# A change to a kernel

A Trainium2 kernel in Tile for eight cores. Each change is traced through the code before it is run; then its result is given, and at the end why.

## The inputs

From the reference program:

~~~python
kernel_name = 'mk_adaln_d1_jaxref_r4_faec64'
~~~

The reference program's inputs, by name, type and shape, before any split over the cores:

~~~text
L0_attn_x: bfloat16 [4, 1024, 1024]
L0_attn_wq_w: bfloat16 [1024, 1024]
L0_attn_wq_b: bfloat16 [1024]
L0_attn_wk_w: bfloat16 [1024, 256]
L0_attn_wk_b: bfloat16 [256]
L0_attn_wv_w: bfloat16 [1024, 256]
L0_attn_wv_b: bfloat16 [256]
L0_attn_wo_w: bfloat16 [1024, 1024]
L0_attn_wo_b: bfloat16 [1024]
L0_ffn_router_w: bfloat16 [4, 1024]
L0_ffn_A: bfloat16 [4, 16, 1024]
L0_ffn_B: bfloat16 [4, 1024, 16]
L0_c: bfloat16 [4, 1024]
L0_wmod: bfloat16 [1024, 6144]
~~~

## The kernel

This version passes the check below.

~~~python
import contextlib
import math
import numpy as np
import concourse.bass as bass
import concourse.tile as tile
from concourse import mybir
from concourse.libnrt import PhysicalAddress, get_dma_mask_from_physical, logical_to_physical_core_id
F32 = mybir.dt.float32
F16 = mybir.dt.float16
BF16 = mybir.dt.bfloat16
ALU = mybir.AluOpType
AF = mybir.ActivationFunctionType
AX = mybir.AxisListType
PSUM = bass.MemoryType.PSUM
EXP_SHIFT = -72.0
CHUNKS = [(0, 256), (256, 128), (384, 128)]
ENGINES_SAME, ENGINES_CROSS = 16, 8
SYNC_DEP = mybir.DependencyInfo(mybir.DependencyClass.Sync, mybir.DependencyReason.DATA)
def input_shard_spec():
    return {"L0_attn_x": (("core_a", "core_b"), "hbm", None)}
def _peer(arm, rank):
    phys = logical_to_physical_core_id(arm.logical - arm.logical % 8 + rank, arm.node_id_4)
    me = int(arm) % 128
    pa = PhysicalAddress.from_phys(phys, node_id=arm.node_id_4)
    mask = get_dma_mask_from_physical(me, phys)
    return {"pid": pa.pnc, "routing_id": pa.rid, "dma_engine_mask": mask}, bin(mask).count("1")
LARGE, SMALL, NONE = range(3)
class Jobs:
    def __init__(self):
        self.queue, self.now, self.held = [], 0, None
    def add(self, name, gen, behind=None, kind=LARGE):
        self.queue.append([name, gen, 0, kind, behind])
    def ready(self, kind):
        return next((j for j in self.queue if j[3] == kind and self.may_run(j)), None)
    def may_run(self, job):
        return job[2] <= self.now and not any(k[0] == job[4] for k in self.queue)
    def advance(self, job):
        try:
            size, wait, held, job[3] = next(job[1])
        except StopIteration:
            size, wait, held = 0.0, 0, False
            self.queue.remove(job)
        job[2] = self.now + wait
        if held:
            self.held = job
        elif self.held is job:
            self.held = None
        return size
    def first_slot(self, credit):
        self.now += 1
        while credit > 0:
            job = self.held or self.ready(LARGE) or self.ready(SMALL)
            if job is None:
                return
            credit -= self.advance(job)
            if self.held is None and job[3] != NONE:
                return
    def second_slot(self):
        if self.held is None and (job := self.ready(SMALL)):
            self.advance(job)
        seen = []
        while job := next((j for j in self.queue if j[3] == NONE and j not in seen), None):
            seen.append(job)
            while job in self.queue and job[3] == NONE and self.may_run(job):
                self.advance(job)
    def finish(self, name):
        while any(j[0] == name for j in self.queue):
            self.advance(self.held or next(j for j in self.queue if j[0] == name))
    def drain(self):
        while self.queue:
            self.now += 1
            for job in list(self.queue):
                if job in self.queue and self.may_run(job):
                    self.advance(job)
                    while self.held:
                        self.advance(job)
def kernel(tc, ins, outs):
    nc = tc.nc
    x, wmod, cin = ins["L0_attn_x"], ins["L0_wmod"], ins["L0_c"]
    wq, wk, wv, wo = (ins["L0_attn_w%s_w" % k] for k in "qkvo")
    bq, bk, bv, bo = (ins["L0_attn_w%s_b" % k] for k in "qkvo")
    router, A, B = ins["L0_ffn_router_w"], ins["L0_ffn_A"], ins["L0_ffn_B"]
    out = outs[0][:, :, :].rearrange("b s d -> (b s) d")
    groups = [list(range(8))]
    pool_only = [mybir.EngineType.Pool]
    in_order = {mybir.EngineType.PE, mybir.EngineType.Activation, mybir.EngineType.DVE}
    pid = nc.partition_id()
    batch = pid // 2
    def after(inst, *earlier):
        for e in earlier:
            tc.add_manual_dep(inst.ins, e.ins.name, SYNC_DEP, reason="keeps the DMA queues free for the exchange")
    with (
        tc.sbuf_pool(name="cst", bufs=1) as cst,
        tc.sbuf_pool(name="wrk", bufs=3) as wrk,
        tc.sbuf_pool(name="ppool", bufs=10) as ppool,
        tc.tile_pool(name="psO", bufs=1, space=PSUM) as psO,
        tc.tile_pool(name="psM", bufs=1, space=PSUM) as psM,
        tc.tile_pool(name="dram", bufs=1, space=bass.MemoryType.DRAM) as dram,
        contextlib.ExitStack() as stack,
    ):
        early_cm = tc.tile_pool(name="psE", bufs=6, space=PSUM)
        psE = early_cm.__enter__()
        nc.scalar.preload_act_table_set("natural_log_exp_and_others")
        csb = cst.tile([32, 128], BF16, name="csb")
        nc.sync.dma_start(csb[:], cin[:, :].rearrange("b (c p) -> (b c) p", p=128))
        ident_d = nc.inline_tensor(np.eye(128, dtype=np.float32))
        identf = cst.tile([128, 128], F32, name="identf")
        nc.scalar.dma_start(identf[:], ident_d[:])
        xs = cst.tile([128, 4, 1024], BF16, name="xs")
        xrows = x[0].rearrange("(t p) d -> p t d", p=128)
        wmA = cst.tile([128, 8, 256], BF16, name="wmA")
        wmB = cst.tile([128, 8, 512], BF16, name="wmB")
        wmv = wmod[:, :].rearrange("(c p) n -> p c n", p=128)
        for t in range(2):
            nc.sync.dma_start(xs[:, t], xrows[:, t])
        nc.sync.dma_start(wmA[:], wmv[:, :, bass.ds(pid * 256, 256)])
        for t in range(2, 4):
            nc.sync.dma_start(xs[:, t], xrows[:, t])
        wks = cst.tile([128, 8, 256], BF16, name="wks")
        nc.sync.dma_start(wks[:], wk[:, :].rearrange("(c p) n -> p c n", p=128))
        brow = cst.tile([10, 128], BF16, name="brow")
        for i in range(2):
            nc.gpsimd.dma_start(
                brow[4 * i : 4 * i + 4, :].rearrange("g (j d) -> g j d", j=4),
                bq[512 * i : 512 * i + 512].rearrange("(j f d) -> f j d", j=4, f=4),
            )
        nc.gpsimd.dma_start(brow[8:10, :], bk[:].rearrange("(g p) -> g p", p=128))
        bvb = cst.tile([128, 256], BF16, name="bvb")
        nc.gpsimd.dma_start(bvb[:], bv[:].unsqueeze(0).to_broadcast([128, 256]))
        mallA = cst.tile([128, 8, 8], F32, name="mallA")
        mallB = cst.tile([128, 8, 16], F32, name="mallB")
        KT = [cst.tile([128, 2, 512], F16, name="KT%d" % k) for k in range(2)]
        V = [[cst.tile([128, 4, 4, 33], F16, name="V%d%d" % (k, i)) for i in range(2)] for k in range(2)]
        land = dram.tile([3, 8, 128, 1024], BF16, name="land")
        last = cst.tile([128, 2, 8, 512], BF16, name="last")
        cc = stack.enter_context(tc.collective(
            replica_groups=groups, sems=11,
            shared_outs=[mallA[:], mallB[:], KT[1][:], V[1][0][:], V[1][1][:], land[:], last[:]],
        ))
        s_mod, s_k, s_v, s_y = cc.sems[0:2], cc.sems[2:4], cc.sems[4:6], cc.sems[6:11]
        stack.enter_context(tc.manual_schedule(engines=in_order))
        epsv = cst.tile([128, 1], F32, name="epsv")
        nc.vector.memset(epsv[:], 1e-5)
        sil = cst.tile([32, 128], F32, name="sil")
        nc.vector.tensor_scalar(sil[:], csb[:], -80.0, -1.0, ALU.max, ALU.mult)
        nc.scalar.activation(sil[:], sil[:], AF.Exp)
        nc.scalar.activation(sil[:], sil[:], AF.Ln, bias=1.0)
        nc.scalar.activation(sil[:], sil[:], AF.Exp, scale=-1.0)
        ident = cst.tile([128, 128], F16, name="ident")
        nc.vector.tensor_copy(ident[:], identf[:])
        identb = cst.tile([128, 128], BF16, name="identb")
        nc.vector.tensor_copy(identb[:], identf[:])
        silh = cst.tile([32, 128], F16, name="silh")
        nc.vector.tensor_mul(silh[:], sil[:], csb[:])
        tp = psM.tile([128, 32], F16, tag="m", name="tp")
        nc.tensor.transpose(tp[:], silh[:], ident[0:32, 0:32])
        silT = cst.tile([128, 4, 8], F16, name="silT")
        modA = cst.tile([128, 16], F32, name="modA")
        modB = cst.tile([128, 32], F32, name="modB")
        def modulation(wm, nb, mall, sem, mod):
            mps = psM.tile([128, nb, 4], F32, tag="m", name="mps")
            for c in range(8):
                for j in range(nb):
                    nc.tensor.matmul(
                        mps[:, j, :], wm[:, c, j * 128 : (j + 1) * 128], silT[:, :, c],
                        start=(c == 0 and j == 0), stop=(c == 7 and j == nb - 1),
                    )
            yield
            mloc = cst.tile([128, nb * 4], F32, name="mloc%d" % nb)
            evacs["mod%d" % nb] = nc.vector.tensor_copy(mloc[:], mps[:].rearrange("p j b -> p (j b)"))
            inc = cc.remote_dma_broadcast_einops(mall[:], mloc[:], remote_sem=sem, repeat="R p f -> S p R f")
            cc.wait_inc(sem, inc, acquire=[mall[:]])
            yield
            nc.vector.tensor_copy(
                mod[:], mall[:].rearrange("p r (j b) -> p (r j) b", b=4)[:, :, bass.ds(batch, 1)].rearrange("p n b -> p (n b)")
            )
            yield
        evacs = {}
        sa, ca = modA[:, 0:8], modA[:, 8:16]
        ga, sb, cb, gb = (modB[:, 8 * v : 8 * v + 8] for v in range(4))
        first_mod = modulation(wmA, 2, mallA, s_mod[0], modA)
        hT = [cst.tile([128, 512], F16, name="hT%d" % c) for c in range(8)]
        xh = cst.tile([128, 4, 1024], F16, name="xh", tag="xh_osb")
        tps = [psE.tile([128, 2, 512], F16, tag="e", name="tps%d" % k) for k in range(4)]
        warm = psO.tile([128, 512], F32, tag="o", name="warm")
        stats = [cst.tile([128, 12], F32, name="st%d" % t) for t in range(4)]
        mvs = [cst.tile([128, 4], F32, name="mv%d" % t) for t in range(4)]
        def ln_stats(t):
            nc.vector.bn_stats(stats[t][:, 0:6], xs[:, t, 0:512])
            nc.vector.bn_stats(stats[t][:, 6:12], xs[:, t, 512:1024])
            nc.vector.bn_aggr(mvs[t][:, 0:2], stats[t][:])
            nc.scalar.activation(mvs[t][:, 2:3], mvs[t][:, 1:2], AF.Ln, bias=epsv[:])
            nc.scalar.activation(mvs[t][:, 2:3], mvs[t][:, 2:3], AF.Exp, scale=-0.5)
        def ln_apply(t, on_act):
            mean, rstd, nmr = mvs[t][:, 0:1], mvs[t][:, 2:3], mvs[t][:, 3:4]
            if on_act:
                nc.vector.scalar_tensor_tensor(nmr, mean, -1.0, rstd, ALU.mult, ALU.mult)
                nc.scalar.activation(xh[:, t], xs[:, t], AF.Identity, bias=nmr, scale=rstd)
            else:
                nc.vector.tensor_scalar(xh[:, t], xs[:, t], mean, rstd, ALU.subtract, ALU.mult)
        def turn(t):
            for c in range(8):
                nc.tensor.transpose(tps[c // 2][:, c % 2, t * 128 : (t + 1) * 128], xh[:, t, c * 128 : (c + 1) * 128], ident[:])
        def warm_up(t, n):
            for k in range(n):
                nc.tensor.matmul(warm[:], identb[:], xs[:, t, 0:512], start=True, stop=True)
        bps = psM.tile([128, 10], BF16, tag="m", name="bps")
        bcol = cst.tile([128, 10], F32, name="bcol")
        ln_stats(0)
        nc.vector.tensor_copy(silT[:].rearrange("p b c -> p (b c)"), tp[:])
        warm_up(0, 5)
        ln_stats(1)
        ln_apply(0, True)
        next(first_mod)
        next(first_mod)
        ln_apply(1, True)
        turn(0)
        ln_stats(2)
        turn(1)
        ln_stats(3)
        ln_apply(2, False)
        warm_up(1, 1)
        nc.tensor.transpose(bps[:], brow[:], identb[0:10, 0:10])
        nc.vector.tensor_copy(bcol[:], bps[:])
        turn(2)
        next(first_mod)
        nc.vector.tensor_scalar_add(ca, ca, 1.0)
        ln_apply(3, False)
        turn(3)
        for c in (0, 2, 1, 3, 4, 6, 5, 7):
            src = tps[c // 2][:, c % 2]
            if c // 2 % 2 == 0:
                nc.vector.tensor_scalar(hT[c][:], src, ca[:, c : c + 1], sa[:, c : c + 1], ALU.mult, ALU.add)
            else:
                nc.scalar.activation(hT[c][:], src, AF.Identity, bias=sa[:, c : c + 1], scale=ca[:, c : c + 1])
        wqs = cst.tile([128, 8, 1024], BF16, name="wqs")
        wqv = wq[:, :].rearrange("(c p) n -> p c n", p=128)
        wvs = cst.tile([128, 8, 256], BF16, name="wvs")
        after(nc.sync.dma_start(wqs[:, :, 0:512], wqv[:, :, 0:512]), evacs["mod2"])
        after(nc.sync.dma_start(wvs[:], wv[:, :].rearrange("(c p) n -> p c n", p=128)), evacs["mod2"])
        for i in range(2):
            nc.gpsimd.memset(V[0][i][:, :, :, 32:33], 1.0)
        QT = cst.tile([128, 8, 512], F16, name="QT")
        wqg = wqs[:].rearrange("p c (i j f d) -> p c i f j d", i=2, j=4, f=4)
        def send_pair(dst, src, sem):
            for arm in tc.SwitchCoreId(pool_only):
                to, n = _peer(arm, (arm.logical % 8) ^ 1)
                assert n == ENGINES_SAME
                cc.remote_dma(dst, src, remote_sem=sem, **to)
            cc.wait_inc(sem, ENGINES_SAME, acquire=[dst])
        def k_proj(i, pool, tag, split=(3,)):
            ps = pool.tile([128, 512], F32, tag=tag, name="kps")
            for n, c in enumerate((0, 2, 1, 3, 4, 6, 5, 7)):
                nc.tensor.matmul(ps[:], wks[:, c, i * 128 : (i + 1) * 128], hT[c][:], start=(n == 0), stop=(n == 7))
                if n in split:
                    yield 4.0, 0, True, LARGE
            for h in range(2):
                dst, src = KT[0][:, i, 256 * h : 256 * h + 256], ps[:, 256 * h : 256 * h + 256]
                if i == 0:
                    nc.scalar.activation(dst, src, AF.Identity, bias=bcol[:, 8:9])
                else:
                    nc.vector.tensor_scalar_add(dst, src, bcol[:, 9:10])
            send_pair(KT[1][:, i], KT[0][:, i], s_k[i])
            yield 4.0, 0, False, NONE
        ordered = {}
        def q_order(g):
            wqp = wrk.tile([128, 8, 128], BF16, name="wqp", tag="wqp", bufs=2)
            nc.vector.tensor_copy(wqp[:].rearrange("p c (j d) -> p c j d", d=32), wqg[:, :, g // 4, g % 4])
            return wqp
        def q_proj(g, pool, tag, split=(3,)):
            wqp = ordered.pop(g) if g in ordered else q_order(g)
            ps = pool.tile([128, 512], F32, tag=tag, name="qps")
            for c in range(8):
                nc.tensor.matmul(ps[:], wqp[:, c], hT[c][:], start=(c == 0), stop=(c == 7))
                if c in split:
                    yield 3.0, 0, True, LARGE
            for h in range(2):
                nc.vector.tensor_scalar_add(QT[:, g, 256 * h : 256 * h + 256], ps[:, 256 * h : 256 * h + 256], bcol[:, g : g + 1])
            if g < 7:
                ordered[g + 1] = q_order(g + 1)
            yield 2.0, 0, False, NONE
        def v_proj(i, pool, tag):
            ps = pool.tile([128, 4, 4, 32], F32, tag=tag, name="vps")
            for t in range(4):
                for c in range(8):
                    nc.tensor.matmul(
                        ps[:, t].rearrange("p j d -> p (j d)"), hT[c][:, t * 128 : (t + 1) * 128], wvs[:, c, i * 128 : (i + 1) * 128],
                        start=(c == 0), stop=(c == 7),
                    )
                if t == 1:
                    yield 4.0, 0, True, LARGE
            evacs["v%d" % i] = nc.vector.tensor_add(
                V[0][i][:, :, :, 0:32], ps[:],
                bvb[:, i * 128 : (i + 1) * 128].rearrange("p (j d) -> p j d", d=32).unsqueeze(1).to_broadcast([128, 4, 4, 32]),
            )
            send_pair(V[1][i][:], V[0][i][:], s_v[i])
            yield 4.0, 0, False, NONE
        ordered[0] = q_order(0)
        for gen in (k_proj(0, psE, "e"), q_proj(0, psE, "e")):
            for _ in gen:
                pass
        early_cm.__exit__(None, None, None)
        psS = stack.enter_context(tc.tile_pool(name="psS", bufs=3, space=PSUM, reuse_waits="tile"))
        wos = cst.tile([128, 8, 1024], BF16, name="wos")
        arows = cst.tile([68, 1024], BF16, name="arows")
        bsb = cst.tile([128, 8, 4, 16], BF16, name="bsb")
        bob = cst.tile([128, 1024], BF16, name="bob")
        def middle_loads():
            after(nc.sync.dma_start(wqs[:, :, 512:1024], wqv[:, :, 512:1024]), evacs["v0"])
            after(nc.sync.dma_start(wmB[:], wmv[:, :, bass.ds(2048 + pid * 512, 512)]), evacs["v0"])
            yield 0.0, 0, False, NONE
        def late_loads():
            first = nc.sync.dma_start(bob[:], bo[:].unsqueeze(0).to_broadcast([128, 1024]))
            after(first, evacs["v1"])
            wov = wo[:, :].rearrange("(cc j f d) n -> j d cc f n", cc=2, j=4, f=4)
            for j in range(4):
                for i in range(2):
                    after(nc.sync.dma_start(wos[32 * j : 32 * j + 32, 4 * i : 4 * i + 4], wov[j, :, i]), evacs["v1"])
            after(nc.sync.dma_start(arows[0:64, :], A[:, :, :].rearrange("e r d -> (e r) d")), evacs["v1"])
            after(nc.sync.dma_start(arows[64:68, :], router[:, :]), evacs["v1"])
            for e in range(4):
                after(nc.sync.dma_start(bsb[:, :, e], B[e].rearrange("(c p) r -> p c r", p=128)), evacs["v1"])
            yield 0.0, 0, False, NONE
        wog = wos[:].bitcast(F16)
        gabc = cst.tile([128, 1024], F16, name="gabc")
        gw = cst.tile([128, 1024], F32, name="gw")
        ART = cst.tile([128, 8, 68], F16, name="ART")
        ARM = cst.tile([128, 8, 68], F16, name="ARM")
        abias = cst.tile([128, 68], F32, name="abias")
        bg = cst.tile([128, 8, 64], F16, name="bg")
        BG = cst.tile([64, 1024], F16, name="BG")
        gah = cst.tile([128, 8], F16, name="gah")
        sbh = cst.tile([128, 8], F16, name="sbh")
        sgn = cst.tile([128, 8], F32, name="sgn")
        def second_modulation():
            mod = modulation(wmB, 4, mallB, s_mod[1], modB)
            next(mod)
            next(mod)
            yield 1.0, 4, False, NONE
            next(mod)
            nc.gpsimd.tensor_scalar_add(cb, cb, 1.0)
            for g_ in (ga, gb):
                nc.gpsimd.tensor_scalar(sgn[:], g_, 0.0, 2.0, ALU.is_ge, ALU.mult)
                nc.gpsimd.tensor_scalar_add(sgn[:], sgn[:], -1.0)
                nc.gpsimd.tensor_mul(g_, g_, sgn[:])
                nc.gpsimd.tensor_scalar_max(g_, g_, 0.25)
                nc.gpsimd.tensor_mul(g_, g_, sgn[:])
            nc.gpsimd.tensor_copy(gah[:], ga)
            nc.gpsimd.tensor_copy(sbh[:], sb)
            yield 0.0, 1, False, NONE
        def gates():
            for hf in range(2):
                ps = psM.tile([128, 512], F32, tag="m", name="gps")
                for k in range(4):
                    c = hf * 4 + k
                    nc.tensor.matmul(ps[:, k * 128 : (k + 1) * 128], gah[:, c : c + 1].to_broadcast([128, 128]), ident[:], start=True, stop=True)
                nc.vector.tensor_copy(gabc[:, hf * 512 : (hf + 1) * 512], ps[:])
                yield 1.0, 1, False, NONE if hf else SMALL
            nc.gpsimd.tensor_mul(gw[:], bob[:], gabc[:])
            for c in range(8):
                nc.vector.tensor_mul(wog[:, c], wos[:, c], gabc[:])
                yield 0.0, 1, False, NONE
        def ffn_weights():
            for hf in range(2):
                ps = psM.tile([128, 4, 68], BF16, tag="m", name="aps")
                for k in range(4):
                    c = hf * 4 + k
                    nc.tensor.transpose(ps[:, k], arows[:, c * 128 : (c + 1) * 128], identb[0:68, 0:68])
                nc.vector.tensor_copy(ART[:, hf * 4 : hf * 4 + 4], ps[:])
                for k in range(4):
                    c = hf * 4 + k
                    nc.vector.tensor_scalar_mul(ARM[:, c], ART[:, c], cb[:, c : c + 1])
                yield 1.0, 1, False, SMALL
            ps = psM.tile([128, 68], F32, tag="m", name="abps")
            for c in range(8):
                nc.tensor.matmul(ps[:], sbh[:, c : c + 1].to_broadcast([128, 128]), ART[:, c], start=(c == 0), stop=(c == 7))
            nc.vector.tensor_copy(abias[:], ps[:])
            yield 1.0, 1, False, NONE
            for c in range(8):
                nc.vector.tensor_scalar(bg[:, c], bsb[:, c].rearrange("p e r -> p (e r)"), gb[:, c : c + 1], 4.0, ALU.mult, ALU.mult)
            yield 1.0, 1, False, SMALL
            ps = psM.tile([64, 8, 128], F16, tag="m", name="bgps")
            for c in range(8):
                nc.tensor.transpose(ps[:, c], bg[:, c], ident[:])
            nc.vector.tensor_copy(BG[:], ps[:].rearrange("p c q -> p (c q)"))
            yield 2.0, 1, False, NONE
        scale = 1.0 / math.sqrt(32.0)
        osb = cst.tile([128, 4, 1024], F16, name="osb", tag="xh_osb")
        ptiles, otile = {}, {}
        def scores(ch, g, kg):
            q0, nq = CHUNKS[ch]
            kpu = 512 // nq
            sp = [psS.tile([128, 2, kpu, nq], F32, tag="s", name="sp%d" % hp) for hp in range(2)]
            for kk in range(kpu):
                for j in range(4):
                    kt = kg * kpu + kk
                    nc.tensor.matmul(
                        sp[j // 2][:, j % 2, kk, :],
                        KT[kt // 4][32 * j : 32 * j + 32, g // 4, kt % 4 * 128 : (kt % 4 + 1) * 128],
                        QT[32 * j : 32 * j + 32, g, q0 : q0 + nq],
                        start=True, stop=True,
                    )
            for hp in range(2):
                pt = ppool.tile([128, 2, kpu, nq], BF16, tag="p", name="pt")
                nc.scalar.activation(pt[:], sp[hp][:], AF.Exp, bias=EXP_SHIFT, scale=scale)
                ptiles[ch, g, kg, hp] = pt
        def pv(ch, g, kg):
            q0, nq = CHUNKS[ch]
            nqt, kpu = nq // 128, 512 // nq
            last_kg = 8 // kpu - 1
            if kg == 0:
                otile[0] = psO.tile([128, nqt, 4, 33], F32, tag="o", name="ot")
            ot = otile[0]
            for hp in range(2):
                pt = ptiles.pop((ch, g, kg, hp))
                for kk in range(kpu):
                    kt = kg * kpu + kk
                    for j2 in range(2):
                        j = hp * 2 + j2
                        for t in range(nqt):
                            nc.tensor.matmul(
                                ot[:, t, j, :], pt[:, j2, kk, t * 128 : (t + 1) * 128], V[kt // 4][g // 4][:, kt % 4, j, :],
                                start=(kg == 0 and hp == 0 and kk == 0 and j2 == 0 and t == 0),
                                stop=(kg == last_kg and hp == 1 and kk == kpu - 1 and j2 == 1 and t == nqt - 1),
                            )
            if kg == last_kg:
                rl = wrk.tile([128, nqt, 4, 1], F32, name="rl", tag="rl")
                nc.vector.reciprocal(rl[:], ot[:, :, :, 32:33])
                t0 = q0 // 128
                nc.vector.tensor_mul(
                    osb[:, t0 : t0 + nqt, g * 128 : (g + 1) * 128].rearrange("p t (j d) -> p t j d", d=32),
                    ot[:, :, :, 0:32], rl[:].to_broadcast([128, nqt, 4, 32]),
                )
                if g == 7:
                    for t in range(t0, t0 + nqt):
                        jobs.add("tail%d" % t, tail(t), "tail%d" % (t - 3))
        ysb = cst.tile([128, 4, 1024], BF16, name="ysb")
        def tail(t):
            final = t == 3
            pool, tag = (psS, "s") if final else (psM, "m")
            ps = pool.tile([128, 8, 128], F16, tag=tag, name="otp")
            oT = wrk.tile([128, 8, 128], F16, name="oT", tag="oT")
            for c in range(8):
                nc.tensor.transpose(ps[:, c], osb[:, t, c * 128 : (c + 1) * 128], ident[:])
            if final:
                nc.scalar.copy(oT[:, 0:4], ps[:, 0:4])
                nc.vector.tensor_copy(oT[:, 4:8], ps[:, 4:8])
            else:
                nc.vector.tensor_copy(oT[:], ps[:])
            yield 2.0, 1, False, LARGE
            xb = wrk.tile([128, 1024], F32, name="xb", tag="xb", bufs=2)
            nc.gpsimd.tensor_add(xb[:], xs[:, t], gw[:])
            x1 = wrk.tile([128, 1024], F32, name="x1", tag="x1")
            st = wrk.tile([128, 2, 6], F32, name="st2", tag="st2")
            for nh in range(2):
                cols = slice(nh * 512, (nh + 1) * 512)
                ps = pool.tile([128, 512], F32, tag=tag, name="wops")
                for c in range(8):
                    nc.tensor.matmul(ps[:], oT[:, c], wog[:, c, cols], start=(c == 0), stop=(c == 7))
                    if c in (2, 5):
                        yield 3.0, 0, True, LARGE
                nc.vector.tensor_add(x1[:, cols], ps[:], xb[:, cols])
                nc.vector.bn_stats(st[:, nh], x1[:, cols])
                if nh == 0:
                    yield 2.0, 1, False, LARGE
            mv = wrk.tile([128, 2], F32, name="mv2", tag="mv2")
            nc.vector.bn_aggr(mv[:], st[:].rearrange("p a b -> p (a b)"))
            yield 2.0, 1, False, NONE
            rstd = wrk.tile([128, 1], F32, name="rstd2", tag="rstd2")
            nc.scalar.activation(rstd[:], mv[:, 1:2], AF.Ln, bias=epsv[:])
            nc.scalar.activation(rstd[:], rstd[:], AF.Exp, scale=-0.5)
            yield 0.0, 1, False, NONE
            xh2 = wrk.tile([128, 1024], F16, name="xh2", tag="xh2")
            for nh in range(2):
                cols = slice(nh * 512, (nh + 1) * 512)
                nc.vector.tensor_scalar(xh2[:, cols], x1[:, cols], mv[:, 0:1], rstd[:], ALU.subtract, ALU.mult)
            yield 0.0, 1, False, LARGE
            ps = pool.tile([128, 8, 128], F16, tag=tag, name="htp")
            hT2 = wrk.tile([128, 8, 128], F16, name="hT2", tag="hT2")
            for c in range(8):
                nc.tensor.transpose(ps[:, c], xh2[:, c * 128 : (c + 1) * 128], ident[:])
            if final:
                nc.scalar.copy(hT2[:, 0:4], ps[:, 0:4])
                nc.vector.tensor_copy(hT2[:, 4:8], ps[:, 4:8])
            else:
                nc.vector.tensor_copy(hT2[:], ps[:])
            yield 2.0, 1, False, SMALL
            ps = pool.tile([128, 68], F32, tag=tag, name="mips")
            for c in range(8):
                nc.tensor.matmul(ps[:], hT2[:, c], ARM[:, c], start=(c == 0), stop=(c == 7))
            ml = wrk.tile([128, 72], F32, name="ml", tag="ml")
            nc.vector.memset(ml[:, 68:72], -3.0e38)
            nc.vector.tensor_add(ml[:, 0:68], ps[:], abias[:])
            top = wrk.tile([128, 8], F32, name="top", tag="top")
            nc.vector.max(top[:], ml[:, 64:72])
            nm = wrk.tile([128, 1], F32, name="nm", tag="nm")
            nc.vector.tensor_scalar_mul(nm[:], top[:, 0:1], -1.0)
            yield 2.0, 1, False, NONE
            ex = wrk.tile([128, 4], F32, name="ex", tag="ex")
            nc.scalar.activation(ex[:], ml[:, 64:68], AF.Exp, bias=nm[:])
            yield 0.0, 1, False, NONE
            gt = wrk.tile([128, 4, 1], F32, name="gt", tag="gt")
            gs = wrk.tile([128, 1], F32, name="gs", tag="gs")
            nc.vector.scalar_tensor_tensor(
                gt[:].rearrange("p e o -> p (e o)"), ml[:, 64:68], top[:, 1:2], ex[:], ALU.is_ge, ALU.mult, accum_out=gs[:]
            )
            nc.vector.reciprocal(gs[:], gs[:])
            mg = wrk.tile([128, 4, 16], F16, name="mg", tag="mg")
            nc.vector.scalar_tensor_tensor(
                mg[:], ml[:, 0:64].rearrange("p (e r) -> p e r", r=16), gs[:], gt[:].to_broadcast([128, 4, 16]), ALU.mult, ALU.mult
            )
            yield 0.0, 1, False, SMALL
            ps = pool.tile([64, 128], F16, tag=tag, name="mgps")
            nc.tensor.transpose(ps[:], mg[:].rearrange("p e r -> p (e r)"), ident[:])
            mgT = wrk.tile([64, 128], F16, name="mgT", tag="mgT")
            nc.vector.tensor_copy(mgT[:], ps[:])
            yield 1.0, 1, False, SMALL
            for nh in range(2):
                cols = slice(nh * 512, (nh + 1) * 512)
                ps = pool.tile([128, 512], F32, tag=tag, name="dps")
                nc.tensor.matmul(ps[:], mgT[:], BG[:, cols], start=True, stop=True)
                nc.vector.tensor_add(ysb[:, t, cols], ps[:], x1[:, cols])
                if final:
                    send(t, nh)
                yield 1.0, 1, False, NONE if nh else SMALL
            if not final:
                send(t, None)
        ov = out.rearrange("(r t p) d -> t p r d", t=4, p=128)
        def send(t, nh):
            cols = slice(0, 1024) if nh is None else slice(nh * 512, (nh + 1) * 512)
            sem = s_y[t + (nh or 0)]
            whole = land[t] if nh is None else last[:, nh]
            for arm in tc.SwitchCoreId(pool_only):
                rank = arm.logical % 8
                if rank == 0:
                    cc.wait_inc(sem, 3 * ENGINES_SAME + 4 * ENGINES_CROSS, acquire=[whole])
                else:
                    to, n = _peer(arm, 0)
                    assert n == (ENGINES_SAME if rank < 4 else ENGINES_CROSS)
                    dst = land[t, rank] if nh is None else last[:, nh, rank]
                    cc.remote_dma(dst, ysb[:, t, cols], remote_sem=sem, **to)
            with tc.If(pid == 0):
                nc.sync.dma_start(ov[t, :, 0, cols], ysb[:, t, cols])
                if nh is None:
                    nc.sync.dma_start(ov[t, :, 1:8], land[t, 1:8].rearrange("r p d -> p r d"))
                else:
                    nc.sync.dma_start(ov[t, :, 1:4, cols], last[:, nh, 1:4])
                    nc.scalar.dma_start(ov[t, :, 4:8, cols], last[:, nh, 4:8])
        late_split = (2, 5)
        jobs = Jobs()
        jobs.add("q1", q_proj(1, psM, "m"))
        jobs.add("v0", v_proj(0, psM, "m"))
        jobs.add("middle", middle_loads(), "v0", NONE)
        for g in (2, 3):
            jobs.add("q%d" % g, q_proj(g, psM, "m"))
        jobs.add("k1", k_proj(1, psM, "m"))
        jobs.add("v1", v_proj(1, psM, "m"))
        jobs.add("late", late_loads(), "v1", NONE)
        jobs.add("q4", q_proj(4, psM, "m"))
        jobs.add("mod", second_modulation(), "q4", SMALL)
        jobs.add("gates", gates(), "mod", SMALL)
        for g in (5, 6, 7):
            jobs.add("q%d" % g, q_proj(g, psM, "m", late_split))
        jobs.add("ffn", ffn_weights(), "mod", SMALL)
        steps = []
        for ch, (q0, nq) in enumerate(CHUNKS):
            steps += [(ch, g, kg) for g in range(8) for kg in range(8 * nq // 512)]
        half = 4 * CHUNKS[0][1] // 512
        own = [(0, g, kg) for g in range(2) for kg in range(half)]
        peer = [(0, g, kg) for g in range(2) for kg in range(half, 2 * half)]
        order = own + peer + steps[4 * half :]
        done = set()
        for n, step in enumerate(order):
            if step[0] == 0:
                jobs.finish("q%d" % step[1])
                if step[1] >= 4:
                    jobs.finish("v1")
            scores(*step)
            jobs.first_slot(3.0)
            if n >= 3:
                jobs.finish("v0")
                for _ in range(2):
                    if steps and steps[0] in done:
                        pv(*steps.pop(0))
            jobs.second_slot()
            done.add(step)
        while steps:
            pv(*steps.pop(0))
        jobs.drain()
~~~

## The check

Each version is built for the chip and then run in the instruction-level simulator with its race detector on. The run must end, and the outputs must be finite and agree with the reference within bounds. A version can fail by a data race, a semaphore race, a deadlock, NaN or inf, wrong values, a read of memory that it has not written, or a refusal by the build. The simulator fills memory that was never written with NaN and refuses most reads of bytes that still belong to an earlier tile. Tile gives a tile its slot at its first write; tiles of one tag take their slots in the order in which the code first writes them, while other ready work may be reordered; a deadlock over slots is found when the kernel is built. The race detector takes semaphore waits and drains, with what follows from them, as order. Queue order serves between TensorE's matmuls and transposes, except in the row-tile case below; on another engine it does not order a compute instruction's write after an earlier compute instruction's read, whatever the distance. It also counts as data races, when nothing orders them, two engines on one PSUM bank and 32-partition quadrant, reads included; two matmuls from different row tiles of one tiling mode into one bank and quadrant; and two Pool instructions in which different Q7 cores both read or both write the same 16 partitions, the cores being counted from each operand's start partition. A wait on an engine's compute instruction covers its earlier compute instructions. Most reads of SBUF or PSUM bytes last written under another tensor's name are refused, padding included.

## Change 1, to the kernel above

~~~diff
--- before.py
+++ after.py
@@ -13,7 +13,8 @@
 AX = mybir.AxisListType
 PSUM = bass.MemoryType.PSUM
 EXP_SHIFT = -72.0
-CHUNKS = [(0, 256), (256, 128), (384, 128)]
+CHUNKS = [(0, 1), (2,), (3,)]
+UNITS = 3
 ENGINES_SAME, ENGINES_CROSS = 16, 8
 SYNC_DEP = mybir.DependencyInfo(mybir.DependencyClass.Sync, mybir.DependencyReason.DATA)
 def input_shard_spec():
@@ -48,15 +49,17 @@
         return size
     def first_slot(self, credit):
         self.now += 1
+        self.closed = False
         while credit > 0:
             job = self.held or self.ready(LARGE) or self.ready(SMALL)
             if job is None:
                 return
             credit -= self.advance(job)
-            if self.held is None and job[3] != NONE:
+            self.closed = self.held is None
+            if self.closed:
                 return
     def second_slot(self):
-        if self.held is None and (job := self.ready(SMALL)):
+        if self.held is None and not self.closed and (job := self.ready(SMALL)):
             self.advance(job)
         seen = []
         while job := next((j for j in self.queue if j[3] == NONE and j not in seen), None):
@@ -92,7 +95,7 @@
     with (
         tc.sbuf_pool(name="cst", bufs=1) as cst,
         tc.sbuf_pool(name="wrk", bufs=3) as wrk,
-        tc.sbuf_pool(name="ppool", bufs=10) as ppool,
+        tc.sbuf_pool(name="ppool", bufs=8) as ppool,
         tc.tile_pool(name="psO", bufs=1, space=PSUM) as psO,
         tc.tile_pool(name="psM", bufs=1, space=PSUM) as psM,
         tc.tile_pool(name="dram", bufs=1, space=bass.MemoryType.DRAM) as dram,
@@ -248,12 +251,12 @@
                 assert n == ENGINES_SAME
                 cc.remote_dma(dst, src, remote_sem=sem, **to)
             cc.wait_inc(sem, ENGINES_SAME, acquire=[dst])
-        def k_proj(i, pool, tag, split=(3,)):
+        def k_proj(i, pool, tag, split=(2, 5)):
             ps = pool.tile([128, 512], F32, tag=tag, name="kps")
             for n, c in enumerate((0, 2, 1, 3, 4, 6, 5, 7)):
                 nc.tensor.matmul(ps[:], wks[:, c, i * 128 : (i + 1) * 128], hT[c][:], start=(n == 0), stop=(n == 7))
                 if n in split:
-                    yield 4.0, 0, True, LARGE
+                    yield 3.0, 0, True, LARGE
             for h in range(2):
                 dst, src = KT[0][:, i, 256 * h : 256 * h + 256], ps[:, 256 * h : 256 * h + 256]
                 if i == 0:
@@ -261,13 +264,13 @@
                 else:
                     nc.vector.tensor_scalar_add(dst, src, bcol[:, 9:10])
             send_pair(KT[1][:, i], KT[0][:, i], s_k[i])
-            yield 4.0, 0, False, NONE
+            yield 2.0, 0, False, NONE
         ordered = {}
         def q_order(g):
             wqp = wrk.tile([128, 8, 128], BF16, name="wqp", tag="wqp", bufs=2)
             nc.vector.tensor_copy(wqp[:].rearrange("p c (j d) -> p c j d", d=32), wqg[:, :, g // 4, g % 4])
             return wqp
-        def q_proj(g, pool, tag, split=(3,)):
+        def q_proj(g, pool, tag, split=(2, 5)):
             wqp = ordered.pop(g) if g in ordered else q_order(g)
             ps = pool.tile([128, 512], F32, tag=tag, name="qps")
             for c in range(8):
@@ -287,20 +290,21 @@
                         ps[:, t].rearrange("p j d -> p (j d)"), hT[c][:, t * 128 : (t + 1) * 128], wvs[:, c, i * 128 : (i + 1) * 128],
                         start=(c == 0), stop=(c == 7),
                     )
-                if t == 1:
-                    yield 4.0, 0, True, LARGE
+                if t in (1, 2):
+                    yield 3.0, 0, True, LARGE
             evacs["v%d" % i] = nc.vector.tensor_add(
                 V[0][i][:, :, :, 0:32], ps[:],
                 bvb[:, i * 128 : (i + 1) * 128].rearrange("p (j d) -> p j d", d=32).unsqueeze(1).to_broadcast([128, 4, 4, 32]),
             )
             send_pair(V[1][i][:], V[0][i][:], s_v[i])
-            yield 4.0, 0, False, NONE
+            yield 2.0, 0, False, NONE
         ordered[0] = q_order(0)
         for gen in (k_proj(0, psE, "e"), q_proj(0, psE, "e")):
             for _ in gen:
                 pass
         early_cm.__exit__(None, None, None)
-        psS = stack.enter_context(tc.tile_pool(name="psS", bufs=3, space=PSUM, reuse_waits="tile"))
+        score_cm = tc.tile_pool(name="psS", bufs=2, space=PSUM, reuse_waits="tile")
+        psS = score_cm.__enter__()
         wos = cst.tile([128, 8, 1024], BF16, name="wos")
         arows = cst.tile([68, 1024], BF16, name="arows")
         bsb = cst.tile([128, 8, 4, 16], BF16, name="bsb")
@@ -386,58 +390,53 @@
             yield 2.0, 1, False, NONE
         scale = 1.0 / math.sqrt(32.0)
         osb = cst.tile([128, 4, 1024], F16, name="osb", tag="xh_osb")
-        ptiles, otile = {}, {}
-        def scores(ch, g, kg):
-            q0, nq = CHUNKS[ch]
-            kpu = 512 // nq
-            sp = [psS.tile([128, 2, kpu, nq], F32, tag="s", name="sp%d" % hp) for hp in range(2)]
-            for kk in range(kpu):
-                for j in range(4):
-                    kt = kg * kpu + kk
-                    nc.tensor.matmul(
-                        sp[j // 2][:, j % 2, kk, :],
-                        KT[kt // 4][32 * j : 32 * j + 32, g // 4, kt % 4 * 128 : (kt % 4 + 1) * 128],
-                        QT[32 * j : 32 * j + 32, g, q0 : q0 + nq],
-                        start=True, stop=True,
-                    )
-            for hp in range(2):
-                pt = ppool.tile([128, 2, kpu, nq], BF16, tag="p", name="pt")
-                nc.scalar.activation(pt[:], sp[hp][:], AF.Exp, bias=EXP_SHIFT, scale=scale)
-                ptiles[ch, g, kg, hp] = pt
-        def pv(ch, g, kg):
-            q0, nq = CHUNKS[ch]
-            nqt, kpu = nq // 128, 512 // nq
-            last_kg = 8 // kpu - 1
-            if kg == 0:
-                otile[0] = psO.tile([128, nqt, 4, 33], F32, tag="o", name="ot")
-            ot = otile[0]
-            for hp in range(2):
-                pt = ptiles.pop((ch, g, kg, hp))
-                for kk in range(kpu):
-                    kt = kg * kpu + kk
-                    for j2 in range(2):
-                        j = hp * 2 + j2
-                        for t in range(nqt):
-                            nc.tensor.matmul(
-                                ot[:, t, j, :], pt[:, j2, kk, t * 128 : (t + 1) * 128], V[kt // 4][g // 4][:, kt % 4, j, :],
-                                start=(kg == 0 and hp == 0 and kk == 0 and j2 == 0 and t == 0),
-                                stop=(kg == last_kg and hp == 1 and kk == kpu - 1 and j2 == 1 and t == nqt - 1),
-                            )
-            if kg == last_kg:
-                rl = wrk.tile([128, nqt, 4, 1], F32, name="rl", tag="rl")
-                nc.vector.reciprocal(rl[:], ot[:, :, :, 32:33])
-                t0 = q0 // 128
-                nc.vector.tensor_mul(
-                    osb[:, t0 : t0 + nqt, g * 128 : (g + 1) * 128].rearrange("p t (j d) -> p t j d", d=32),
-                    ot[:, :, :, 0:32], rl[:].to_broadcast([128, nqt, 4, 32]),
+        ptiles, otile, pv_left = {}, {}, {}
+        def scores(units):
+            sp = psS.tile([128, UNITS, 4, 128], F32, tag="s", name="sp")
+            n = len(units)
+            for u, j in sorted(((u, j) for u in range(n) for j in range(4)), key=lambda a: next(k for k in range(99) if k % 4 == a[1] and (k % 3 if n == 3 else k // 4) == a[0])):
+                ch, g, kt, t = units[u]
+                nc.tensor.matmul(
+                    sp[:, u, j, :],
+                    KT[kt // 4][32 * j : 32 * j + 32, g // 4, kt % 4 * 128 : (kt % 4 + 1) * 128],
+                    QT[32 * j : 32 * j + 32, g, t * 128 : (t + 1) * 128],
+                    start=True, stop=True,
                 )
-                if g == 7:
-                    for t in range(t0, t0 + nqt):
-                        jobs.add("tail%d" % t, tail(t), "tail%d" % (t - 3))
+            pt = ppool.tile([128, UNITS, 4, 128], BF16, tag="p", name="pt")
+            nc.scalar.activation(pt[:, 0:n], sp[:, 0:n], AF.Exp, bias=EXP_SHIFT, scale=scale)
+            for u in range(n):
+                ptiles[units[u]] = pt[:, u]
+        def pv(unit):
+            ch, g, kt, t = unit
+            tiles = CHUNKS[ch]
+            left = pv_left.setdefault((ch, g), 8 * len(tiles))
+            if left == 8 * len(tiles):
+                otile[0] = psO.tile([128, len(tiles), 4, 33], F32, tag="o", name="ot")
+            ot, pt = otile[0], ptiles.pop(unit)
+            for j in range(4):
+                nc.tensor.matmul(
+                    ot[:, t - tiles[0], j, :], pt[:, j, :], V[kt // 4][g // 4][:, kt % 4, j, :],
+                    start=(left == 8 * len(tiles) and j == 0), stop=(left == 1 and j == 3),
+                )
+            pv_left[ch, g] = left - 1
+            if left > 1:
+                return False
+            rl = wrk.tile([128, len(tiles), 4, 1], F32, name="rl", tag="rl")
+            nc.vector.reciprocal(rl[:], ot[:, :, :, 32:33])
+            t0 = tiles[0]
+            nc.vector.tensor_mul(
+                osb[:, t0 : t0 + len(tiles), g * 128 : (g + 1) * 128].rearrange("p t (j d) -> p t j d", d=32),
+                ot[:, :, :, 0:32], rl[:].to_broadcast([128, len(tiles), 4, 32]),
+            )
+            if g == 7:
+                for t in tiles:
+                    jobs.add("tail%d" % t, tail(t), "tail%d" % (t - 3))
+            return True
         ysb = cst.tile([128, 4, 1024], BF16, name="ysb")
+        late = {}
         def tail(t):
             final = t == 3
-            pool, tag = (psS, "s") if final else (psM, "m")
+            pool, tag = (late["pool"], "l") if final else (psM, "m")
             ps = pool.tile([128, 8, 128], F16, tag=tag, name="otp")
             oT = wrk.tile([128, 8, 128], F16, name="oT", tag="oT")
             for c in range(8):
@@ -546,9 +545,8 @@
                 else:
                     nc.sync.dma_start(ov[t, :, 1:4, cols], last[:, nh, 1:4])
                     nc.scalar.dma_start(ov[t, :, 4:8, cols], last[:, nh, 4:8])
-        late_split = (2, 5)
         jobs = Jobs()
-        jobs.add("q1", q_proj(1, psM, "m"))
+        jobs.add("q1", q_proj(1, psM, "m", (3,)))
         jobs.add("v0", v_proj(0, psM, "m"))
         jobs.add("middle", middle_loads(), "v0", NONE)
         for g in (2, 3):
@@ -560,30 +558,35 @@
         jobs.add("mod", second_modulation(), "q4", SMALL)
         jobs.add("gates", gates(), "mod", SMALL)
         for g in (5, 6, 7):
-            jobs.add("q%d" % g, q_proj(g, psM, "m", late_split))
+            jobs.add("q%d" % g, q_proj(g, psM, "m"))
         jobs.add("ffn", ffn_weights(), "mod", SMALL)
-        steps = []
-        for ch, (q0, nq) in enumerate(CHUNKS):
-            steps += [(ch, g, kg) for g in range(8) for kg in range(8 * nq // 512)]
-        half = 4 * CHUNKS[0][1] // 512
-        own = [(0, g, kg) for g in range(2) for kg in range(half)]
-        peer = [(0, g, kg) for g in range(2) for kg in range(half, 2 * half)]
-        order = own + peer + steps[4 * half :]
-        done = set()
-        for n, step in enumerate(order):
-            if step[0] == 0:
-                jobs.finish("q%d" % step[1])
-                if step[1] >= 4:
-                    jobs.finish("v1")
-            scores(*step)
+        units = [(ch, g, kt, t) for ch, tiles in enumerate(CHUNKS) for g in range(8) for kt in range(8) for t in tiles]
+        first_two = [u for u in units if u[0] == 0 and u[1] < 2]
+        order = [u for u in first_two if u[2] < 4] + [u for u in first_two if u[2] >= 4] + units[len(first_two) :]
+        steps = [order[k : k + UNITS] for k in range(0, len(order), UNITS)]
+        done = []
+        for n, step in enumerate(steps):
+            for ch, g, kt, t in step:
+                if ch == 0:
+                    jobs.finish("q%d" % g)
+                    if g >= 4:
+                        jobs.finish("k1")
+            scores(step)
             jobs.first_slot(3.0)
-            if n >= 3:
+            if n >= 5:
                 jobs.finish("v0")
-                for _ in range(2):
-                    if steps and steps[0] in done:
-                        pv(*steps.pop(0))
+                for _ in range(4):
+                    if not units or units[0] not in done:
+                        break
+                    if units[0][1] == 4:
+                        jobs.finish("v1")
+                    if pv(units.pop(0)):
+                        break
             jobs.second_slot()
-            done.add(step)
-        while steps:
-            pv(*steps.pop(0))
+            if n:
+                done += steps[n - 1]
+        while units:
+            pv(units.pop(0))
+        score_cm.__exit__(None, None, None)
+        late["pool"] = stack.enter_context(tc.tile_pool(name="psL", bufs=6, space=PSUM, reuse_waits="tile"))
         jobs.drain()
~~~

### Trace

1. The hunks in order.
 - `CHUNKS` becomes tuples of 128-row query tiles; `UNITS = 3` is new.
 - `Jobs`: `self.closed` is set in `first_slot` and read in `second_slot`.
 - `ppool`: bufs 10 to 8.
 - `k_proj`, `q_proj`, `v_proj`: other yield points (psM tag "m").
 - `psS`: bufs 3 to 2, held by `score_cm` and closed by hand.
 - `scores`: one PSUM tile `sp` [128, 3, 4, 128] F32, one exp, one `pt` of [128, 3, 4, 128] BF16.
 - `pv`: works per unit, with the counter `pv_left`; psO tag "o".
 - `tail(3)`: takes `late["pool"]`, tag "l".
 - Main loop: 256 units in steps of three, new `finish` calls, then `psL` with 6 bufs.

2. Jobs. Does `second_slot` read `closed` before it exists? Each trip calls `jobs.first_slot(3.0)` first, and that begins with `self.closed = False`, so it is always set. A held job still runs with no other LARGE or SMALL job between its parts: `self.held or self.ready(LARGE)`, and `finish` advances `self.held` first. The extra yields carry held=True, so no other user of the single "m" bank starts between the halves of an accumulation. This closes.

3. SBUF space. One `pt` is 3·4·128·2 = 3072 bytes, so ppool grows from 10·2048 = 20480 to 8·3072 = 24576 bytes. The rest, per partition and padded to 32 bytes: the cst tiles up to `mallB` 26880, KT and V 8320, `last` 16384, small tiles to `mloc4` 1664, hT 8192, xh/osb 8192, stats, mvs and bcol 448, wqs 16384, wvs 4096, QT 8192, wos 16384, arows through `sgn` 16896, ysb 8192: 140224. The wrk tags: wqp 4096, oT, xh2 and hT2 18432, xb 8192, x1 12288, small ones 2976: 45984. The sum is 140224 + 45984 + 24576 = 210784. The Trainium skill gives about 208 KiB usable, so roughly 2 KB remain. It fits by the printed tiles.

4. PSUM space. `sp` is 3·4·128·4 = 6144 bytes, three banks; two buffers take six. psO and psM take one each: eight in all. `psL` opens after `score_cm.__exit__`, with six one-bank slots. The largest "l" tile is 8·128·2 = 2048 bytes. This fits.

5. Is `late["pool"]` read before it is set? `tail` is a generator, so the lookup happens at its first `advance`. `tail3` is added when unit (2,7,7,3) is consumed. That unit is number 256, in step 85 alone (85·3 = 255). `done += steps[n - 1]` never adds step 85, so the unit is left for `while units`, after the loop. The first advance of `tail3` comes in `drain`, after the assignment. Closed.

6. ppool slots. Steps 0 to 5 are scored before the first pv at n = 5, six of eight slots. pv at n = 5 and 6 takes order positions 0–7; n = 7 takes 16 and 17; n = 8 takes 18–20; n = 9 takes 21–23 and finishes g = 0; n = 10 takes 8–11. Steps 0 and 1 are free after n = 6, steps 6 and 7 after n = 8 and 9, step 2 after n = 10. Could step 10 lock up? Steps 8 and 9 take the slots of steps 0 and 1, so its exp takes that of step 6, free after pv of n = 8, which is already earlier on the PE queue. PE does not need exp 10 until scores(12) takes that `sp` slot. No cycle.

7. Data for scores and pv. For chunk 0, `jobs.finish("q%d" % g)` precedes each use of QT, and `jobs.finish("k1")` precedes g ≥ 4, which reads `KT[..][:, 1]`. `v0` is finished from n = 5, and `v1` when `units[0][1] == 4`. Writers and the `wait_inc` acquire therefore precede the reads in the trace.

8. pv accumulation. For chunk 0, `left` runs 16 to 1. start is set only at left = 16, j = 0, clearing the bank's bits; the other columns find clear bits and overwrite, then accumulate. stop falls at left = 1, j = 3. All contract over 128 rows, so there is no row tiling here. Each of kt 0..7 is taken once per t. Sound.

9. Partial step. The last step has n = 1; the exp reads `sp[:, 0:1]` and writes `pt[:, 0:1]`, so the unwritten banks are not read.

10. Row tiles in `scores`. The operands are `KT[...][32 * j : 32 * j + 32, ...]` and `QT[32 * j : 32 * j + 32, ...]`: j selects the row tile, all in one 32-row mode. The output is `sp[:, u, j, :]`. One u spans 4·128 fp32 = 2048 bytes, one bank, so bank u holds j = 0..3, four different row tiles on all four quadrants. In the removed code `sp[j // 2][:, j % 2, kk, :]` had a 2048-byte step in j % 2, so each j had its own bank.

11. Does the sort key separate them? For n = 3 it picks k in 0..11 with j = k % 4 and u = k % 3. The issue order is (u0,j0), (u1,j1), (u2,j2), (u0,j3), (u1,j0), (u2,j1), (u0,j2), and so on. Neighbours differ in bank, but bank 0 gets k = 0 on row tile 0 and k = 3 on row tile 3, with only row tiles 1 and 2 between. Nothing on row tile 3 in this step precedes k = 3, and no wait stands between them. The Trainium skill says matmuls on distinct row groups run concurrently, starting about 4 ns apart, so k = 3 starts while k = 0 streams its 128 columns.

12. Could a semaphore stand there? Both write one tile from one engine, and Tile gives two TensorE instructions queue order only, which does not serve across row tiles. The exp waits on the matmuls afterwards, not between them. The Trainium skill also says different row tiles may not access one bank at the same time, leaving the synchronisation to software, and reports the collision error or wrong sums. Disjoint columns do not help, since the conflict is by bank and quadrant. In step 85 it is plainer: k = 0..3 all go to bank 0 in succession.

13. Weighing. Space is tight but fits, slots show no cycle, and the job order covers the reads. The certain fault is in the first call of `scores` on every core: k = 0 and k = 3 put row tiles 0 and 3 into bank 0 of `sp`, unordered, and this recurs in every step. The forecast is a data race of the PSUM bank kind.

Verdict before the run: it fails with a data race (chance of passing: 11 in 100).

### Result

The version failed with a data race.

~~~text
concourse.bass_interp.WorkerRaceCondition: Worker process crashed during simulation: 1 (exit code 1), 2 (exit code 1), 3 (exit code 1), 4 (exit code 1), 5 (exit code 1), 6 (exit code 1), 7 (exit code 1), 8 (exit code 1)
Worker 1 raised bass_rust.PsumBankConflict: PSUM bank conflict (core 0): PE WRITE(sp_865) and the earlier PE WRITE(sp_865) both use PSUM bank 2, partitions 0-31, and nothing orders them: the earlier instruction is PE instruction #146 and engine PE is only synchronized with PE instructions through #144. PSUM collision: two Tensor Engine matmuls from different row tiles (stationary operands at SBUF partitions 0 and 96, tiling mode 32x128) write the same PSUM bank quadrant (partitions 0-127 and 0-127) without ordering. The PE array runs different row tiles of one tiling mode concurrently; on trn2 [cut]
Prior Instruction I-866 :  PE Matmult wait:S[Activation_88]>=19 out=[dt.float32@sp_865_set:[[1536, 128], [1, 128]]] in=[dt.float16@QT_304_set:[[4096, 32], [1, 128]], dt.float16@KT0_145_set:[[1024, 32], [1, 128]]] start_tensor_calc=True stop_tensor_calc=True tile_size=(32, 128) tile_position=(0, 0) ldweights=False  layer=timed_kernel
Current Instruction I-869 :  PE Matmult out=[dt.float32@sp_865_set+384:[[1536, 128], [1, 128]]] in=[dt.float16@QT_304_set+393216:[[4096, 32], [1, 128]], dt.float16@KT0_145_set+98304:[[1024, 32], [1, 128]]] start_tensor_calc=True stop_tensor_calc=True tile_size=(32, 128) tile_position=(96, 0) ldweights=False  layer=timed_kernel
Prior Instruction Traceback:
File "kernel.py", line 574, in kernel
scores(step)
File "kernel.py", line 399, in scores
nc.tensor.matmul(
~~~

## Trying a fix

Step 11 of the trace found it: I-866, tile_position (0, 0), and I-869, (96, 0), write sp_865 in PSUM bank 2, and PE is synchronized only through #144. Three banks cannot separate four row tiles, so this repair gives each bank one j.

~~~diff
--- before.py
+++ after.py
@@ -395,12 +395,13 @@
             sp = psS.tile([128, UNITS, 4, 128], F32, tag="s", name="sp")
             n = len(units)
-            for u, j in sorted(((u, j) for u in range(n) for j in range(4)), key=lambda a: next(k for k in range(99) if k % 4 == a[1] and (k % 3 if n == 3 else k // 4) == a[0])):
-                ch, g, kt, t = units[u]
-                nc.tensor.matmul(
-                    sp[:, u, j, :],
-                    KT[kt // 4][32 * j : 32 * j + 32, g // 4, kt % 4 * 128 : (kt % 4 + 1) * 128],
-                    QT[32 * j : 32 * j + 32, g, t * 128 : (t + 1) * 128],
-                    start=True, stop=True,
-                )
+            for kk in range(4):
+                for u in range(n):
+                    ch, g, side, t, j = units[u]
+                    nc.tensor.matmul(
+                        sp[:, u, kk, :],
+                        KT[side][32 * j : 32 * j + 32, g // 4, kk * 128 : (kk + 1) * 128],
+                        QT[32 * j : 32 * j + 32, g, t * 128 : (t + 1) * 128],
+                        start=True, stop=True,
+                    )
             pt = ppool.tile([128, UNITS, 4, 128], BF16, tag="p", name="pt")
             nc.scalar.activation(pt[:, 0:n], sp[:, 0:n], AF.Exp, bias=EXP_SHIFT, scale=scale)
@@ -408,5 +409,5 @@
                 ptiles[units[u]] = pt[:, u]
         def pv(unit):
-            ch, g, kt, t = unit
+            ch, g, side, t, j = unit
             tiles = CHUNKS[ch]
             left = pv_left.setdefault((ch, g), 8 * len(tiles))
@@ -414,8 +415,8 @@
                 otile[0] = psO.tile([128, len(tiles), 4, 33], F32, tag="o", name="ot")
             ot, pt = otile[0], ptiles.pop(unit)
-            for j in range(4):
+            for kk in range(4):
                 nc.tensor.matmul(
-                    ot[:, t - tiles[0], j, :], pt[:, j, :], V[kt // 4][g // 4][:, kt % 4, j, :],
-                    start=(left == 8 * len(tiles) and j == 0), stop=(left == 1 and j == 3),
+                    ot[:, t - tiles[0], j, :], pt[:, kk, :], V[side][g // 4][:, kk, j, :],
+                    start=(left == 8 * len(tiles) and kk == 0), stop=(left == 1 and kk == 3),
                 )
             pv_left[ch, g] = left - 1
@@ -561,11 +562,11 @@
             jobs.add("q%d" % g, q_proj(g, psM, "m"))
         jobs.add("ffn", ffn_weights(), "mod", SMALL)
-        units = [(ch, g, kt, t) for ch, tiles in enumerate(CHUNKS) for g in range(8) for kt in range(8) for t in tiles]
+        units = [(ch, g, side, t, j) for ch, tiles in enumerate(CHUNKS) for g in range(8) for side in range(2) for t in tiles for j in range(4)]
         first_two = [u for u in units if u[0] == 0 and u[1] < 2]
-        order = [u for u in first_two if u[2] < 4] + [u for u in first_two if u[2] >= 4] + units[len(first_two) :]
+        order = [u for u in first_two if u[2] == 0] + [u for u in first_two if u[2] == 1] + units[len(first_two) :]
         steps = [order[k : k + UNITS] for k in range(0, len(order), UNITS)]
         done = []
         for n, step in enumerate(steps):
-            for ch, g, kt, t in step:
+            for ch, g, side, t, j in step:
                 if ch == 0:
                     jobs.finish("q%d" % g)
~~~

Each unit now holds one head j over four key tiles, so a bank of sp receives one row tile; a later step reaches it only after the exp. There are still 256 units and 16 or 8 per output group, so pv_left, slots and space keep their counts. The one start per output bank remains. The risk is a fault behind the first, in the job order or the handover to psL, which no run has yet reached. Chance of passing: 80 in 100.

The patched version passed the check.

The run confirms the regrouping: with one `j` per bank of `sp`, the whole kernel passes, the handover to `psL` included; it was not run on a chip. The patch cures the fault and adds no wait. The three-bank exp, `UNITS = 3` and the two-buffer `psS` remain. Given up is the use of all four row tiles inside one step: three units now bring three. The hunks were not tested one by one.

## Why change 1 failed

The rule, in the message and in the Trainium skill's PSUM page, is that row tiles of one tiling mode run concurrently and may not write one bank and quadrant unordered. The kernel before the change was protected by `sp[j // 2][:, j % 2, kk, :]`, one bank per `j`.

The fault is real on the chip too: the skill page reports measured error 1004 at four or more fp32 columns per matmul; here there are 128.

The trace in hindsight. The forecast was right. Steps 10 to 12 decided it.

Workers 1 to 8 all exited, but the printed message gives the conflict for worker 1 (core 0) alone; that it arises on every core follows from the code, which issues these matmuls alike on all of them. The crash came during simulation, so the build had accepted the space and slots of steps 3, 4 and 6. That first result did not test the job-order findings of step 7. The patched version keeps the job code, the tile sizes and the pools, and its pass agrees with those findings.

To carry over. When 32-row matmuls are regrouped across PSUM banks, list for each bank which operand start partitions write it; spacing them apart in issue order gives no ordering between row tiles.
